# A change to a kernel

A Trainium2 kernel in raw Bass. Each change is traced through the code before it is run; then its result is given, and at the end why.

## The inputs

From the reference program:

~~~python
kernel_name = 'mk_flamingo_gated_d2_seqx_r8_9a874c'
~~~

The reference program's inputs, by name, type and shape:

~~~text
x: float32 [16, 64, 256]
ctx_512: float32 [16, 64, 64]
g_xattn: float32 [2]
g_ffn: float32 [2]
L0_ffn_wq_gate: int32 [704, 256]
L0_ffn_s_gate: float32 [704]
L0_ffn_wq_up: int32 [704, 256]
L0_ffn_s_up: float32 [704]
L0_ffn_wq_down: int32 [256, 704]
L0_ffn_s_down: float32 [256]
L1_xattn_Wc: float32 [256, 256]
L1_xattn_bc: float32 [256]
L1_ffn_gate_w: float32 [32, 256]
L1_ffn_w_gate_proj: float32 [32, 96, 256]
L1_ffn_w_up_proj: float32 [32, 96, 256]
L1_ffn_w_down_proj: float32 [32, 256, 96]
~~~

## The kernel

This version passes the check below. Parts that the changes do not touch are left out, as marked.

~~~python
from contextlib import ExitStack
import concourse.bass as bass
from concourse import mybir
ALU = mybir.AluOpType
ACT = mybir.ActivationFunctionType
AX = mybir.AxisListType
F32 = mybir.dt.float32
F32R = mybir.dt.float32r
I32 = mybir.dt.int32
P = 128
DM = 256
KC = DM // P
TT = 8
TOK = TT * P
HT = TT // 2
BATCH = 16
SEQ = 64
KEYS = 64
G = 4
BLK = 512
EXPERTS = 32
INNER = 96
TOPK = 8
EPQ = 4
CPQ = EPQ * INNER // P
QUADS = EXPERTS // EPQ
WPACK = 3 * DM
EPS = 1e-5
ZERO_POINT = 128.0
HIDDEN = 704
F0 = (HIDDEN + P - 1) // P
MC = EXPERTS * INNER // P
NEG = -3.0e38
VW = 72
VPAD = 80
RING = 3
SLOTS = 6
WRAW = 3
QP = 4
QT = TT // QP
QTOK = TOK // QP
PASS = tuple((q * F0, (q + 1) * F0) for q in range(QP)) + tuple((QP * F0 + h * MC, QP * F0 + (h + 1) * MC)
                                                              for h in range(2))
MOE0 = QP * F0
STEPS = MOE0 + 2 * MC
LOADS = F0 + 2 * MC
GB, UB, MASK = 0, 1, 7
DB = ((2, 2),) * QP + ((2, 3), (4, 5))
SB, PB, VB, MB = 4, 5, 6, 7
SB2 = 3
BACK = ((2, 3, 2, 3), (2, 3, 6, 0))
TWO = 12
X_TWO = 2
ALONE = 15
BESIDE = {0: (((0, 15),), ((0, 16),)), 1: (((0, 17),), ()), 2: (((0, 18),), ((0, 19),)), 3: (((0, 20),), ()),
          4: (((0, 21),), ()), 5: (((0, 22),), ()),
          6: (((0, 23),), ((0, 24),)), 7: (((0, 25),), ()), 8: (((0, 26),), ((0, 27),)), 9: (((0, 28),), ()),
          10: (((0, 29),), ()), 11: (((0, 30),), ()),
          12: (((0, 31),), ((0, 32),)), 13: (((0, 33),), ((0, 34),)), 14: (((1, 0),), ((0, 35),)),
          15: (((1, 1),), ((1, 2), (0, 36))), 16: (((1, 3),), ((1, 4), (0, 37))),
          17: (((1, 5),), ((1, 6), (0, 38))), 18: (((1, 7),), ((1, 8),)), 19: (((1, 9),), ((1, 10),)),
          20: (((1, 11),), ()), 21: (((1, 12),), ()), 22: (((1, 13),), ((1, 14),))}
BESIDE.update({s: ((), ((2, s - 28),)) for s in range(28, 45)})
START = {14: 0, 27: 1}
ROUTED = (22, 44)
BACK_AT = {7: 0, 13: 1, 19: 2, 25: 3}
PREP = 3
LAG = {"y": (4, 5), "project": (5, 6), "residual": (6, 7), "apply": (7, 8), "turn": (7, 9), "split": (8, 10),
       "logits": (8, 10)}
def due(stage, h, i):
    t, odd = divmod(i - LAG[stage][h], 2)
    return [] if odd or not 0 <= t < HT else [h * HT + t]
def beside(s, place):
    return BESIDE[s][place] if s in BESIDE else ()
def pass_of(s):
    return next(p for p, (a, b) in enumerate(PASS) if a <= s < b)
def first(s):
    return s == PASS[pass_of(s)][0]
def last(s):
    return s + 1 == PASS[pass_of(s)][1]
def tokens(p):
    return slice(p * QTOK, (p + 1) * QTOK) if p < QP else slice((p - QP) * BLK, (p - QP + 1) * BLK)
def tiles(p):
    return range(p * QT, (p + 1) * QT) if p < QP else range((p - QP) * HT, (p - QP + 1) * HT)
def backs(p):
    return p * QT if p < QP else TT + (p - QP) * HT
def width(s):
    return QTOK if s < MOE0 else BLK
def quad(s):
    return (s - PASS[pass_of(s)][0]) // CPQ
class Chain:
    def __init__(self, eng, sem):
        self.eng, self.sem, self.n = eng, sem, 0
    def mark(self, ins):
        ins.then_inc(self.sem, 1)
        self.n += 1
        return self.n
    def wait(self, value=None):
        self.eng.wait_ge(self.sem, self.n if value is None else value)
    def link(self, ins):
        self.mark(ins)
        self.wait()
class Attention:
    def __init__(self, layer, kv_heads, vbd, sb, sem):
        self.layer, self.hk = layer, kv_heads
        self.d = DM // G // kv_heads
        self.ns = kv_heads * KEYS
        self.npair = kv_heads // 2
        self.units = 4 if layer == 0 else 2
        self.total = self.units * TT
        self.scale = float(self.d) ** -0.5
        self.vbd = vbd
        n = f"a{layer}_"
        self.kmask = sb(n + "kmask", [P, kv_heads])
        self.k_ready = sem(n + "k_ready")
        self.v_ready = sem(n + "v_ready")
        self.ones_ready = sem(n + "ones_ready")
        self.mean_ready = sem(n + "mean_ready")
        self.mean2_ready = sem(n + "mean2_ready")
        self.var_ready = sem(n + "var_ready")
        self.pow_ready = sem(n + "pow_ready")
        self.rstd_ready = sem(n + "rstd_ready")
        self.xn_ready = sem(n + "xn_ready")
        self.qh_ready = sem(n + "qh_ready")
        self.q_split = sem(n + "q_split")
        self.q_transposed = sem(n + "q_transposed")
        self.q_ready = sem(n + "q_ready")
        self.scored = sem(n + "scored")
        self.sub_done = sem(n + "sub_done")
        self.p_ready = sem(n + "p_ready")
        self.pt_done = sem(n + "pt_done")
        self.pts_ready = sem(n + "pts_ready")
        self.av_done = sem(n + "av_done")
        self.y_done = sem(n + "y_done")
        self.x_done = sem(n + "x_done")
        self.xb_ready = sem(n + "xb_ready")
        self.yt_done = sem(n + "yt_done")
        self.yts_ready = sem(n + "yts_ready")
        self.proj_done = sem(n + "proj_done")
        self.var2_ready = sem(n + "var2_ready")
        self.pow2_ready = sem(n + "pow2_ready")
        self.rstd2_ready = sem(n + "rstd2_ready")
        self.xm_ready = sem(n + "xm_ready")
        self.xt_done = sem(n + "xt_done")
        self.xh_ready = sem(n + "xh_ready")
        self.xl_ready = sem(n + "xl_ready")
        self.chain = sem(n + "chain")
    def tile(self, n):
        return n // self.units
    def values_of(self, pair, b):
        at = (pair * BATCH + b) * VW
        return self.vbd[:, at:at + VW]
    def diagonal(self, half, start, step, n):
        size = BATCH * VW
        return self.vbd[half, start:start + self.npair * (size + step)].rearrange(
            "p (j r) -> p j r", r=size + step)[:, :, 0:size].rearrange("p j (b w) -> p j b w", w=VW)[:, :, :, 0:n]
    def part(self, n):
        u = n % self.units
        return (u // 2, [u % 2]) if self.layer == 0 else (u, [0, 1])
    def doubled(self, n):
        return self.layer == 0 and n < TWO
    def p_before(self, n):
        return n - 2 if self.layer == 0 and n <= TWO else n - 1
    def s_before(self, n):
        return n - 2 if self.layer == 0 else n - 1
    def s_bank(self, n):
        return SB2 if self.layer == 0 and n % 2 else SB
    def p_bank(self, n):
        return GB if self.doubled(n) and n % 2 else PB
    def v_bank(self, q):
        return UB if self.layer == 0 and 2 * q < TWO and q % 2 else VB
    def v_before(self, q):
        return q - 2 if self.layer == 0 and 2 * q <= TWO else q - 1
    def x_bank(self, t):
        if self.layer == 0:
            return DB[0][0] if t < X_TWO else MB
        return MB if t < HT else SB
    def m_bank(self, t):
        if self.layer == 0:
            return MB
        return SB2 if t < HT else PB
class Feed:
    def __init__(self, sem):
        n = "f_"
        self.w_loaded = [sem(n + f"w_loaded{i}") for i in range(WRAW)]
        self.wf_ready = sem(n + "wf_ready")
        self.wh_ready = sem(n + "wh_ready")
        self.w_split = sem(n + "w_split")
        self.g_done = sem(n + "g_done")
        self.u_done = sem(n + "u_done")
        self.s_ready = sem(n + "s_ready")
        self.sg_done = sem(n + "sg_done")
        self.m_done = sem(n + "m_done")
        self.h_full = sem(n + "h_full")
        self.hh_ready = sem(n + "hh_ready")
        self.h_split = sem(n + "h_split")
        self.dn_done = sem(n + "dn_done")
        self.ot_act = sem(n + "ot_act")
        self.ot_dve = sem(n + "ot_dve")
        self.back_done = sem(n + "back_done")
        self.x_done = sem(n + "x_done")
class Route:
    def __init__(self, sem):
        self.gw_split = sem("r_gw_split")
        self.logits_done = sem("r_logits_done")
        self.d_ready = sem("r_d_ready")
        self.e_ready = sem("r_e_ready")
        self.w_ready = sem("r_w_ready")
        self.wt_done = sem("r_wt_done")
        self.wt_hi = sem("r_wt_hi")
        self.wt_lo = sem("r_wt_lo")
        self.sel_loaded = sem("r_sel_loaded")
        self.sel_ready = sem("r_sel_ready")
        self.spread_done = sem("r_spread_done")
        self.chain = sem("r_chain")
def build(nc, x_in, ctx_t, ctx_in, g_xattn, g_ffn, w0, s_gate, s_up, s_down, wc_t, bc, gate_t, w1, ident_in,
          kmask0, kmask1, sel_in, out):
    with ExitStack() as stack:
        def sb(name, shape, dt=F32):
            return stack.enter_context(nc.sbuf_tensor(name, shape, dt))
        def sem(name):
            return stack.enter_context(nc.semaphore(name))
        kbd = sb("kbd", [P, RING, 2, 2, 512], F32R)
        vbd0 = sb("vbd0", [P, 4 * BATCH * VW + VPAD])
        vbd1 = sb("vbd1", [P, 2 * BATCH * VW + VPAD])
        A = [Attention(0, 8, vbd0, sb, sem), Attention(1, 4, vbd1, sb, sem)]
        F = Feed(sem)
        R = Route(sem)
        x = sb("x", [P, TT, DM])
        ident = sb("ident", [P, P])
        ctx_k = sb("ctx_k", [P, BATCH, KEYS])
        kh = sb("kh", [P, BATCH, KEYS], F32R)
        kl = sb("kl", [P, BATCH, KEYS])
        ctx_v = sb("ctx_v", [P, BATCH, 64])
        tg = sb("tg", [P, 4])
        sg = sb("sg", [P, F0])
        su = sb("su", [P, F0])
        sgh = sb("sgh", [P, F0])
        suh = sb("suh", [P, F0])
        sd = sb("sd", [P, KC])
        sdt = sb("sdt", [P, KC])
        wc = sb("wc", [P, KC, DM])
        bcb = sb("bcb", [P, DM])
        gw = sb("gw", [P, KC, EXPERTS])
        gwh = sb("gwh", [P, KC, EXPERTS], F32R)
        gwl = sb("gwl", [P, KC, EXPERTS], F32R)
        neghalf = sb("neghalf", [P, TT])
        one = sb("one", [P, 1])
        stats = sb("stats", [P, TT, 6])
        mv = sb("mv", [P, TT, 2])
        ve = sb("ve", [P, TT])
        rstd = sb("rstd", [P, TT])
        nmean = sb("nmean", [P, TT])
        nmr = sb("nmr", [P, TT])
        xn = sb("xn", [P, DM])
        stats2 = sb("stats2", [P, 6])
        mv2 = sb("mv2", [P, 2])
        ve2 = sb("ve2", [P, 1])
# ... lines 259 to 280 left out
        t_t = sb("t_t", [P, 2, BLK])
        h_t = sb("h_t", [P, 2, BLK])
        hh = sb("hh", [P, 2, BLK], F32R)
        hl = sb("hl", [P, 2, BLK], F32R)
        ot = sb("ot", [P, KC, BLK])
        lg = sb("lg", [P, HT, EXPERTS])
# ... lines 287 to 293 left out
        bank = [stack.enter_context(nc.psum_tensor(f"bank{i}", [P, 512], F32)) for i in range(8)]
# ... lines 295 to 313 left out
        def keys(ops, a, t, r, ready):
            b = slice(2 * t, 2 * t + 2)
            shape = [P, 2, a.hk, KEYS]
            part = kh[:].bitcast(F32) if r == 0 else kl[:]
            slot = (a.layer * TT + t) % RING
            return ops.tensor_tensor(kbd[:, slot, r, :, 0:a.ns].rearrange("p b (h t) -> p b h t", t=KEYS),
                                     part[:, b, :].unsqueeze(2).to_broadcast(shape),
                                     a.kmask[:].unsqueeze(1).unsqueeze(3).to_broadcast(shape), ALU.mult
                                     ).then_inc(ready, 1)
        def value_ones(eng, ops, a):
            for e in range(2):
                ops.memset(a.diagonal(slice(64 * e, 64 * e + 64), 64 + e, 2, 1), 1.0).then_inc(a.ones_ready, 1)
                eng.wait_ge(a.ones_ready, e + 1)
        @block.sync
        def _(sp):
# ... lines 329 to 344 left out
            def load(i):
                if i >= WRAW:
                    sp.wait_ge(F.wf_ready if i - WRAW < F0 else F.w_split, i - WRAW + 1)
                dst, src = (wrawi, w0[i:i + 1]) if i < F0 else (wraw, w1[(i - F0) % MC:(i - F0) % MC + 1])
                sp.dma_start(dst[:, i % WRAW, :], src.rearrange("a p n -> (a p) n")).then_inc(F.w_loaded[i % WRAW], 16)
# ... lines 350 to 356 left out
            sp.dma_start(sel_raw, sel_in).then_inc(R.sel_loaded, 16)
            def store(t0, t1):
                for t in range(t0, t1):
                    sp.wait_ge(F.x_done, TT + t + 1)
                    sp.dma_start(out_v[:, t, :], x[:, t, :]).then_inc(stored, 16)
# ... lines 362 to 368 left out
        def _(pool):
            ops = nc.gpsimd
            def power(a, t0, t1):
                pool.wait_ge(a.var_ready, t1)
                ops.tensor_tensor(rstd[:, t0:t1], ve[:, t0:t1], neghalf[:, 0:t1 - t0], ALU.pow
                                  ).then_inc(a.pow_ready, t1 - t0)
                pool.wait_ge(a.pow_ready, t1)
                pool.wait_ge(a.mean_ready, t1)
                ops.tensor_tensor(nmr[:, t0:t1], nmean[:, t0:t1], rstd[:, t0:t1], ALU.mult
                                  ).then_inc(a.rstd_ready, t1 - t0)
            def power2(a, t):
                pool.wait_ge(a.var2_ready, t + 1)
                if t:
                    pool.wait_ge(a.xm_ready, t)
                elif a.layer == 1:
                    pool.wait_ge(A[0].xm_ready, TT)
                ops.tensor_tensor(rstd2[:], ve2[:], neghalf[:, 0:1], ALU.pow).then_inc(a.pow2_ready, 1)
                pool.wait_ge(a.pow2_ready, t + 1)
                pool.wait_ge(a.mean2_ready, t + 1)
                ops.tensor_tensor(nmr2[:], nmean2[:], rstd2[:], ALU.mult).then_inc(a.rstd2_ready, 1)
            def q_split(a, t):
                src = xn[:].rearrange("p (g d) -> p g d", g=G)
                pool.wait_ge(a.xn_ready, t + 1)
                if t:
                    pool.wait_ge(a.q_transposed, t)
                elif a.layer == 1:
                    pool.wait_ge(A[0].q_transposed, TT)
                ops.tensor_tensor(qs[:, :, 0, :], src, one[:].unsqueeze(2).to_broadcast([P, G, 64]), ALU.mult
                                  ).then_inc(a.qh_ready, 1)
                pool.wait_ge(a.qh_ready, t + 1)
                ops.tensor_tensor(qs[:, :, 1, :], src, qs[:, :, 0, :].bitcast(F32), ALU.subtract
                                  ).then_inc(a.q_split, 1)
            def key_part(a, t, r):
                if a.layer == 1 and t == 0 and r == 0:
                    pool.wait_ge(w_const, 16 * 7)
                old = a.layer * TT + t - RING
                if old >= TT:
                    pool.wait_ge(A[1].scored, A[1].units * (old - TT + 1))
                elif old >= 0:
                    pool.wait_ge(A[0].scored, A[0].units * (old + 1))
                keys(ops, a, t, r, a.k_ready)
            def w_low(i):
                src = wf[:, i % 2, :] if i < F0 else wraw[:, i % WRAW, :]
                pool.wait_ge(F.wh_ready, i + 1)
                slot = (i if i < F0 else i - F0) % SLOTS
                ops.tensor_tensor(wl[:, slot, :], src, wh[:, slot, :].bitcast(F32), ALU.subtract
                                  ).then_inc(F.w_split, 1)
            def tick0(n):
                a, (t, u) = A[0], divmod(n, 4)
                if u == 0 and t + 2 < TT:
                    key_part(a, t + 2, 0)
                if n == 3:
                    pool.wait_ge(kh_ready, 2)
                    ops.tensor_tensor(kl[:, 8:BATCH], ctx_k[:, 8:BATCH], kh[:, 8:BATCH].bitcast(F32), ALU.subtract
                                      ).then_inc(kl_ready, 1)
                if u == 1 and t + 2 < TT:
                    power(a, t + 2, t + 3)
                    if n == 9:
                        pool.wait_ge(kl_ready, 3)
                    key_part(a, t + 2, 1)
                if u == 2 and 0 <= t - 1 < TT:
                    pool.wait_ge(a.y_done, 2 * t)
                    ops.tensor_tensor(x[:, t - 1, :], x[:, t - 1, :], yt[:, (t - 1) % 2, :], ALU.add).then_inc(a.x_done, 1)
                if u == 3 and 0 <= t - 1 < TT:
                    power2(a, t - 1)
                if u == 3 and t + 2 < TT:
                    q_split(a, t + 2)
                if t == TT - 1 and u in (1, 3):
                    for r in range(2):
                        key_part(A[1], u // 2, r)
                if n == 12:
                    pool.wait_ge(scales_ready, 1)
                    ops.tensor_tensor(suh[:], sgh[:], su[:], ALU.mult).then_inc(suh_ready, 1)
                if n >= 4 and (n - 4) % 3 == 0 and (n - 4) // 3 < F0:
                    w_low((n - 4) // 3)
            def tick1(h, i):
                a, (t, u), t0 = A[1], divmod(i, 2), h * HT
                for b in due("residual", h, i):
                    power2(a, b)
                if u == 0 and t + 2 < HT:
                    q_split(a, t0 + t + 2)
                if u == 0 and 0 <= t - 2 < HT:
                    b = t0 + t - 2
                    if b >= 2:
                        pool.wait_ge(a.x_done, b - 1)
                    ops.tensor_tensor(xb[:, b % 2, :], x[:, b, :], bcb[:], ALU.add).then_inc(a.xb_ready, 1)
                if u == 1 and t < HT and t0 + t + 2 < TT:
                    for r in range(2):
                        key_part(a, t0 + t + 2, r)
            def tick(k, n):
                tick0(n) if k == 0 else tick1(k - 1, n)
            half = 4 * BATCH * VW // 2
            ops.memset(vbd0[:, half:], 0.0).then_inc(v_zeroed[0], 1)
            ops.memset(one[:], 1.0).then_inc(neg_ready, 1)
            ops.memset(neghalf[:], -0.5).then_inc(neg_ready, 1)
            pool.wait_ge(kh_ready, 1)
            ops.tensor_tensor(kl[:, 0:4], ctx_k[:, 0:4], kh[:, 0:4].bitcast(F32), ALU.subtract).then_inc(kl_ready, 1)
            pool.wait_ge(neg_ready, 2)
            power(A[0], 0, 2)
            q_split(A[0], 0)
            q_split(A[0], 1)
            pool.wait_ge(kl_ready, 1)
            pool.wait_ge(m_loaded, 16)
            for r in range(2):
                key_part(A[0], 1, r)
            pool.wait_ge(v_zeroed[0], 2)
            value_ones(pool, ops, A[0])
            pool.wait_ge(kh_ready, 2)
            ops.tensor_tensor(kl[:, 4:8], ctx_k[:, 4:8], kh[:, 4:8].bitcast(F32), ALU.subtract).then_inc(kl_ready, 1)
            pool.wait_ge(kl_ready, 2)
            for n in range(ALONE + 1):
                tick0(n)
            for s in range(STEPS):
                if s in START:
                    tick1(START[s], 0)
                for k, n in beside(s, 0):
                    tick(k, n + 1)
                m = s - MOE0 + PREP - 1
                if 0 <= m < 2 * MC:
                    pool.wait_ge(F.h_split, s)
                    w_low(F0 + m)
                for k, n in beside(s, 1):
                    tick(k, n + 1)
                if s == 6:
                    ops.memset(vbd1[:], 0.0).then_inc(v_zeroed[1], 1)
                    pool.wait_ge(v_zeroed[1], 1)
                    value_ones(pool, ops, A[1])
                if s + 2 in START:
                    pool.wait_ge(bcb_ready, 1)
                    t = START[s + 2] * HT
                    power(A[1], t, t + 2)
                    q_split(A[1], t)
                if s + 1 in START:
                    t = START[s + 1] * HT
                    power(A[1], t + 2, t + 4)
                    q_split(A[1], t + 1)
        @block.scalar
        def _(act):
            def copy(dst, src, scale=1.0):
                return nc.scalar.activation(dst, src, ACT.Copy, scale=scale)
            def values(a):
                act.wait_ge(v_zeroed[a.layer], 2 - a.layer)
                for e in range(2):
                    half = slice(64 * e, 64 * e + 64)
                    copy(a.diagonal(half, e * a.d, 2 * a.d, a.d),
                         ctx_v[half].rearrange("p b (j r) -> p j b r", r=2 * a.d)[:, :, :, e * a.d:(e + 1) * a.d],
                         tg[half, 0:1] if a.layer == 0 else 1.0).then_inc(a.v_ready, 1)
            def q_copy(a, t):
                act.wait_ge(a.q_transposed, t + 1)
                if t >= 2:
                    act.wait_ge(a.scored, a.units * (t - 1))
                elif a.layer == 1:
                    act.wait_ge(A[0].scored, A[0].total)
                copy(qt[:, t % 2], bank[a.m_bank(t)][:].rearrange("p (g b s) -> p b g s", b=2, s=SEQ)
                     ).then_inc(a.q_ready, 1)
            def layer_norm(a, t):
                act.wait_ge(a.rstd_ready, t + 1)
                if t:
                    act.wait_ge(a.q_split, t)
                elif a.layer == 1:
                    act.wait_ge(A[0].q_split, TT)
                nc.scalar.activation(xn[:].rearrange("p (g h d) -> p h g d", g=G, d=a.d),
                                     x[:, t, :].rearrange("p (h g d) -> p h g d", g=G, d=a.d), ACT.Identity,
                                     bias=nmr[:, t:t + 1], scale=rstd[:, t:t + 1]).then_inc(a.xn_ready, 1)
            def next_apply(a, t):
                act.wait_ge(a.rstd2_ready, t + 1)
                if t:
                    act.wait_ge(a.xt_done, t)
                elif a.layer == 1:
                    act.wait_ge(A[0].xt_done, TT)
                nc.scalar.activation(xm[:], x[:, t, :], ACT.Identity, bias=nmr2[:], scale=rstd2[:]
                                     ).then_inc(a.xm_ready, 1)
            def scales():
                act.wait_ge(w_const, 16 * 7)
                act.wait_ge(tanh_ready, 1)
                copy(sgh[:], sg[:], 0.5).then_inc(scales_ready, 1)
                copy(sdt[:], sd[:], tg[:, 2:3]).then_inc(sdt_ready, 1)
                copy(bcb[:], bcb[:], tg[:, 1:2]).then_inc(bcb_ready, 1)
            def exp(a, n):
                act.wait_ge(a.sub_done, n + 1)
                if n >= 2:
                    act.wait_ge(a.pt_done, n - 1)
                elif a.layer == 1:
                    act.wait_ge(A[0].pt_done, A[0].total)
                nc.scalar.activation(pt[:, n % 2, :], dt_[:, n % 2, :], ACT.Exp, scale=a.scale).then_inc(a.p_ready, 1)
            def pt_copy(a, n):
                act.wait_ge(a.pt_done, n + 1)
                if n >= 2:
                    act.wait_ge(a.av_done, n - 1)
                elif a.layer == 1:
                    act.wait_ge(A[0].av_done, A[0].total)
                for j in (0, 2):
                    copy(pts[:, n % 2, j:j + 2, :], bank[a.p_bank(n)][:, j * P:(j + 2) * P].rearrange(
                        "p (j c) -> p j c", c=P)).then_inc(a.pts_ready, 1)
            def yt_copy(t):
                a = A[1]
                act.wait_ge(a.yt_done, t + 1)
                if t:
                    act.wait_ge(a.proj_done, t)
                copy(yts[:], bank[a.m_bank(t)][:, 0:DM].rearrange("p (k c) -> p k c", c=P)).then_inc(a.yts_ready, 1)
            def x_high(a, t):
                act.wait_ge(a.xt_done, t + 1)
                if a.layer == 1:
                    act.wait_ge(F.u_done, PASS[t // QT][1])
                copy(xh[:, :, t * P:(t + 1) * P], bank[a.x_bank(t)][:, 0:DM].rearrange("p (k c) -> p k c", c=P)
                     ).then_inc(a.xh_ready, 1)
            def w_float(i):
                act.wait_ge(F.w_loaded[i % WRAW], 16 * (i // WRAW + 1))
                if i >= 2:
                    act.wait_ge(F.w_split, i - 1)
                nc.scalar.activation(wf[:, i % 2, :], wrawi[:, i % WRAW, :], ACT.Copy, bias=-ZERO_POINT
                                     ).then_inc(F.wf_ready, 1)
            def w_high(i):
                if i < F0:
                    act.wait_ge(F.wf_ready, i + 1)
                    src, slot = wf[:, i % 2, :], i
                else:
                    act.wait_ge(F.w_loaded[i % WRAW], 16 * (i // WRAW + 1))
                    act.wait_ge(F.dn_done, i + 1)
                    src, slot = wraw[:, i % WRAW, :], (i - F0) % SLOTS
                copy(wh[:, slot, :], src).then_inc(F.wh_ready, 1)
            def tick0(n):
                a, (t, u) = A[0], divmod(n, 4)
                if u == 3 and t + 1 < TT:
                    q_copy(a, t + 1)
                if u == 2 and 0 <= t - 2 < TT:
                    x_high(a, t - 2)
                if 0 <= n - 1 < a.total:
                    pt_copy(a, n - 1)
                if n < a.total:
                    exp(a, n)
                if 2 <= n < 2 + 3 * F0 and (n - 2) % 3 == 0:
                    w_float((n - 2) // 3)
                if 3 <= n < 3 + 3 * F0 and (n - 3) % 3 == 0:
                    w_high((n - 3) // 3)
                if u == 0 and 0 <= t - 2 < TT:
                    next_apply(a, t - 2)
                if u == 3 and t + 2 < TT:
                    layer_norm(a, t + 2)
                if n == 10:
                    scales()
                if n == 12:
                    act.wait_ge(R.sel_loaded, 16)
                    copy(sel[:], sel_raw).then_inc(R.sel_ready, 1)
                if n == 27:
                    values(A[1])
            def tick1(h, i):
                a, (t, u), t0, n = A[1], divmod(i, 2), h * HT, h * HT * 2 + i
                if u == 1 and t + 1 < HT:
                    q_copy(a, t0 + t + 1)
                for b in due("project", h, i):
                    yt_copy(b)
                for b in due("split", h, i):
                    x_high(a, b)
                if 0 <= i - 1 < 2 * HT:
                    pt_copy(a, n - 1)
                if i < 2 * HT:
                    exp(a, n)
                for b in due("apply", h, i):
                    next_apply(a, b)
                if u == 0 and t + 2 < HT:
                    layer_norm(a, t0 + t + 2)
            def tick(k, n):
                tick0(n) if k == 0 else tick1(k - 1, n)
            def gate(s):
                c, w = s % F0, width(s)
                act.wait_ge(F.g_done, s + 1)
                if s >= 2:
                    act.wait_ge(F.sg_done, s - 1)
                nc.scalar.activation(s_t[:, s % 2, 0:w], bank[GB][:, 0:w], ACT.Tanh,
                                     scale=sgh[:, c:c + 1] if s < MOE0 else 0.5).then_inc(F.s_ready, 1)
            def round_h(s):
                w = width(s)
                if s < MOE0:
                    act.wait_ge(F.m_done, s + 1)
                else:
                    act.wait_ge(F.h_full, s - MOE0 + 1)
                if s >= 2:
                    act.wait_ge(F.dn_done, s - 1)
                copy(hh[:, s % 2, 0:w], h_t[:, s % 2, 0:w]).then_inc(F.hh_ready, 1)
            def take_out(p):
                act.wait_ge(F.dn_done, PASS[p][1])
                if p:
                    act.wait_ge(F.back_done, backs(p))
                if p < QP:
                    act.wait_ge(R.sel_ready, 1)
                    act.wait_ge(sdt_ready, 1)
                    for h in range(KC):
                        copy(ot[:, h, 0:QTOK], bank[DB[p][h]][:, h * QTOK:(h + 1) * QTOK], sdt[:, h:h + 1]
                             ).then_inc(F.ot_act, 1)
                else:
                    copy(ot[:, 0, :], bank[DB[p][0]][:], tg[:, 3:4]).then_inc(F.ot_act, 1)
            def route_exp(h):
                act.wait_ge(R.d_ready, h + 1)
                nc.scalar.activation(ew[:], ew[:], ACT.Exp).then_inc(R.e_ready, 1)
            def route_high(h):
                act.wait_ge(R.wt_done, h + 1)
                copy(wts[0:EXPERTS, h, :], bank[PB][0:EXPERTS, :]).then_inc(R.wt_hi, 1)
# ... lines 667 to 707 left out
        def _(dve):
            ops = nc.vector
            chains = [Chain(dve, a.chain) for a in A]
            routing = Chain(dve, R.chain)
            def ln_stats(a, t0, t1):
                c = chains[a.layer]
                for t in range(t0, t1):
                    done = c.mark(ops.bn_stats(stats[:, t, :], x[:, t, :]))
                c.wait(done)
                for t in range(t0, t1):
                    done = c.mark(ops.bn_aggr(mv[:, t, :], stats[:, t, :]))
                c.wait(done)
                ops.tensor_scalar(nmean[:, t0:t1].unsqueeze(2), mv[:, t0:t1, 0:1], -1.0, None, ALU.mult
                                  ).then_inc(a.mean_ready, t1 - t0)
                ops.tensor_scalar(ve[:, t0:t1].unsqueeze(2), mv[:, t0:t1, 1:2], EPS, None, ALU.add
                                  ).then_inc(a.var_ready, t1 - t0)
            def maximum(a, n):
                dve.wait_ge(a.scored, n + 1)
                s = bank[a.s_bank(n)][:].rearrange("p (h t) -> p h t", t=KEYS)
                return chains[a.layer].mark(ops.reduce_max(mx[:, n % 2, :], s, AX.X))
            def shift(a, n, done):
                chains[a.layer].wait(done)
                if n >= 2:
                    dve.wait_ge(a.p_ready, n - 1)
                elif a.layer == 1:
                    dve.wait_ge(A[0].p_ready, A[0].total)
                ops.tensor_tensor(dt_[:, n % 2, :].rearrange("p (h t) -> p h t", t=KEYS),
                                  bank[a.s_bank(n)][:].rearrange("p (h t) -> p h t", t=KEYS),
                                  mx[:, n % 2, :].unsqueeze(2).to_broadcast([P, 8, KEYS]), ALU.subtract
                                  ).then_inc(a.sub_done, 1)
            def normalise(a, t, b2):
# ... lines 739 to 754 left out
            def residual(t):
                a = A[1]
                dve.wait_ge(a.xb_ready, t + 1)
                dve.wait_ge(a.proj_done, t + 1)
                ops.scalar_tensor_tensor(x[:, t, :], bank[a.m_bank(t)][:, 0:DM], tg[:, 1:2], xb[:, t % 2, :],
                                         ALU.mult, ALU.add).then_inc(a.x_done, 1)
            def next_stats(a, t):
                c = chains[a.layer]
                dve.wait_ge(a.x_done, t + 1)
                c.link(ops.bn_stats(stats2[:], x[:, t, :]))
                c.link(ops.bn_aggr(mv2[:], stats2[:]))
                if t:
                    dve.wait_ge(a.rstd2_ready, t)
                elif a.layer == 1:
                    dve.wait_ge(A[0].rstd2_ready, TT)
                ops.tensor_scalar(nmean2[:], mv2[:, 0:1], -1.0, None, ALU.mult).then_inc(a.mean2_ready, 1)
                ops.tensor_scalar(ve2[:], mv2[:, 1:2], EPS, None, ALU.add).then_inc(a.var2_ready, 1)
            def x_low(a, t):
                dve.wait_ge(a.xh_ready, t + 1)
                tok = slice(t * P, (t + 1) * P)
                ops.tensor_tensor(xl[:, :, tok], bank[a.x_bank(t)][:, 0:DM].rearrange("p (k c) -> p k c", c=P),
                                  xh[:, :, tok].bitcast(F32), ALU.subtract).then_inc(a.xl_ready, 1)
            def tick0(n):
                a, (t, u) = A[0], divmod(n, 4)
                if n < a.total:
                    done = maximum(a, n)
                if n < TWO:
                    shift(a, n, done)
                if u == 0 and 0 <= t - 1 < TT:
                    normalise(a, t - 1, 0)
                if u == 1 and t + 2 < TT:
                    if t == 0:
                        dve.wait_ge(x_loaded[1], 16)
                    ln_stats(a, t + 2, t + 3)
                if u == 2 and 0 <= t - 1 < TT:
                    normalise(a, t - 1, 1)
                if u == 2 and 0 <= t - 2 < TT:
                    x_low(a, t - 2)
                if u == 3 and 0 <= t - 1 < TT:
                    next_stats(a, t - 1)
                if TWO <= n < a.total:
                    shift(a, n, done)
                if n == 26:
                    ops.tensor_copy(gwh[:], gw[:]).then_inc(R.gw_split, 1)
                    dve.wait_ge(R.gw_split, 1)
                    ops.tensor_tensor(gwl[:], gw[:], gwh[:].bitcast(F32), ALU.subtract).then_inc(R.gw_split, 1)
            def tick1(h, i):
                a, (t, u), t0, n = A[1], divmod(i, 2), h * HT, h * HT * 2 + i
                if i < 2 * HT:
                    done = maximum(a, n)
                for b in due("residual", h, i):
                    residual(b)
                if 0 <= i - 3 < 2 * HT:
                    normalise(a, (n - 3) // 2, (n - 3) % 2)
                for b in due("residual", h, i):
                    next_stats(a, b)
                for b in due("split", h, i):
                    x_low(a, b)
                if i < 2 * HT:
                    shift(a, n, done)
            def tick(k, n):
                tick0(n) if k == 0 else tick1(k - 1, n)
            def gate(s):
                k, w = s % 2, width(s)
                dve.wait_ge(F.s_ready, s + 1)
                ops.scalar_tensor_tensor(t_t[:, k, 0:w], s_t[:, k, 0:w], 1.0, bank[GB][:, 0:w], ALU.add, ALU.mult
                                         ).then_inc(F.sg_done, 1)
            def multiply(s):
                k, w = s % 2, width(s)
                dve.wait_ge(F.u_done, s + 1)
                dve.wait_ge(F.sg_done, s + 1)
                if s < MOE0:
                    c = s % F0
                    dve.wait_ge(suh_ready, 1)
                    ops.scalar_tensor_tensor(h_t[:, k, 0:w], bank[UB][:, 0:w], suh[:, c:c + 1], t_t[:, k, 0:w],
                                             ALU.mult, ALU.mult).then_inc(F.m_done, 1)
                else:
                    ops.tensor_tensor(t_t[:, k, :], bank[UB][:], t_t[:, k, :], ALU.mult).then_inc(F.m_done, 1)
            def weigh(s):
                k = s % 2
                dve.wait_ge(F.m_done, s + 1)
                dve.wait_ge(R.spread_done, (pass_of(s) - QP) * QUADS + quad(s) + 1)
                ops.tensor_tensor(h_t[:, k, :], bank[MASK][:], t_t[:, k, :], ALU.mult).then_inc(F.h_full, 1)
            def split_h(s):
                k, w = s % 2, width(s)
                dve.wait_ge(F.hh_ready, s + 1)
                ops.tensor_tensor(hl[:, k, 0:w], h_t[:, k, 0:w], hh[:, k, 0:w].bitcast(F32), ALU.subtract
                                  ).then_inc(F.h_split, 1)
            def take_out(p):
                dve.wait_ge(F.dn_done, PASS[p][1])
                dve.wait_ge(F.back_done, backs(p))
                ops.tensor_scalar(ot[:, 1, :], bank[DB[p][1]][:], tg[:, 3:4], None, ALU.mult).then_inc(F.ot_dve, 1)
            def add_quarter(p):
                t0, t1 = p * QT, (p + 1) * QT
                dve.wait_ge(F.back_done, t1)
                ops.tensor_tensor(x[:, t0:t1, :], bank[DB[p][0]][:].rearrange("p (t d) -> p t d", d=DM),
                                  x[:, t0:t1, :], ALU.add).then_inc(F.x_done, QT)
            def add_tile(p, t):
                tile = tiles(p)[t]
                dve.wait_ge(F.back_done, backs(p) + t + 1)
                ops.tensor_tensor(x[:, tile, :], bank[BACK[p - QP][t]][:, 0:DM], x[:, tile, :], ALU.add).then_inc(F.x_done, 1)
            def route(h):
                dve.wait_ge(R.logits_done, h + 1)
                if h:
                    dve.wait_ge(R.wt_done, h)
                routing.link(ops.tensor_copy(lg[:], bank[A[1].m_bank(h * HT)][:, 3 * P:4 * P].rearrange(
                    "p (t e) -> p t e", e=EXPERTS)))
                for t in range(HT):
                    done = routing.mark(ops.max(top[:, t, :], lg[:, t, :]))
                routing.wait(done)
                ops.tensor_tensor(ew[:], lg[:], top[:, :, 0:1].to_broadcast([P, HT, EXPERTS]), ALU.subtract
                                  ).then_inc(R.d_ready, 1)
                for t in range(HT):
                    done = routing.mark(ops.match_replace(rep[:, t, :], top[:, t, :], lg[:, t, :], NEG))
                routing.wait(done)
                routing.link(ops.tensor_tensor(rep[:], rep[:], lg[:], ALU.not_equal))
            def route_norm(h):
                dve.wait_ge(R.e_ready, h + 1)
                routing.link(ops.tensor_tensor(ew[:], ew[:], rep[:], ALU.mult))
                routing.link(ops.reduce_sum(esum[:], ew[:], AX.X))
                routing.link(ops.reciprocal(esum[:], esum[:]))
                ops.scalar_tensor_tensor(ew[:], ew[:], 0.5, esum[:].unsqueeze(2).to_broadcast([P, HT, EXPERTS]),
                                         ALU.mult, ALU.mult).then_inc(R.w_ready, 1)
            def route_low(h):
                dve.wait_ge(R.wt_hi, h + 1)
                ops.tensor_tensor(wts[EXPERTS:2 * EXPERTS, h, :], bank[PB][0:EXPERTS, :],
                                  wts[0:EXPERTS, h, :].bitcast(F32), ALU.subtract).then_inc(R.wt_lo, 1)
            ops.memset(vbd0[:, 0:4 * BATCH * VW // 2], 0.0).then_inc(v_zeroed[0], 1)
            dve.wait_ge(x_loaded[0], 16)
            ln_stats(A[0], 0, 2)
            dve.wait_ge(m_loaded, 16)
            dve.wait_ge(kh_ready, 1)
            keys(ops, A[0], 0, 0, k0_ready)
            dve.wait_ge(kl_ready, 1)
            keys(ops, A[0], 0, 1, k0_ready)
            for n in range(ALONE + 1):
                tick0(n)
            for s in range(STEPS):
                if s:
                    split_h(s - 1)
                if s - 2 in ROUTED:
                    route_low(ROUTED.index(s - 2))
                if s in START:
                    tick1(START[s], 0)
                for k, n in beside(s, 0):
                    tick(k, n + 1)
                if s in BACK_AT:
                    add_quarter(BACK_AT[s])
                gate(s)
                multiply(s)
                if s >= MOE0:
                    weigh(s)
                if s - 1 in ROUTED:
                    route_norm(ROUTED.index(s - 1))
                for k, n in beside(s, 1):
                    tick(k, n + 1)
                if s == PASS[QP + 1][0]:
                    take_out(QP)
                if 0 <= s - PASS[QP + 1][0] - 1 < HT:
                    add_tile(QP, s - PASS[QP + 1][0] - 1)
                if s in BACK_AT:
                    dve.wait_ge(F.x_done, backs(BACK_AT[s] + 1))
                    ln_stats(A[1], backs(BACK_AT[s]), backs(BACK_AT[s] + 1))
                if s in ROUTED:
                    route(ROUTED.index(s))
            split_h(STEPS - 1)
            take_out(QP + 1)
            for t in range(HT):
                add_tile(QP + 1, t)
        @block.tensor
        def _(pe):
            def q_transposes(a, t):
                pe.wait_ge(a.q_split, t + 1)
                if t:
                    pe.wait_ge(a.q_ready, t)
                if a.layer == 0 and t - 3 >= X_TWO:
                    pe.wait_ge(a.xl_ready, t - 2)
                if a.layer == 1 and t == 0:
                    pe.wait_ge(A[0].sub_done, A[0].total)
                if a.layer == 1 and t > HT:
                    pe.wait_ge(a.pts_ready, 2 * (2 * t - 2))
                for g in range(G):
                    done = nc.tensor.transpose(bank[a.m_bank(t)][:, g * P:(g + 1) * P],
                                               qs[:, g, :, :].rearrange("p r d -> p (r d)").bitcast(F32), ident[:])
                done.then_inc(a.q_transposed, 1)
            def scores(a, n):
                t = a.tile(n)
                if n % a.units == 0:
                    if a.layer == 0:
                        pe.wait_ge(a.k_ready if t else k0_ready, 2 * t if t else 2)
                    else:
                        pe.wait_ge(a.k_ready, 2 * (t + 1))
                    pe.wait_ge(a.q_ready, t + 1)
                if a.s_before(n) >= 0:
                    pe.wait_ge(a.sub_done, a.s_before(n) + 1)
                elif a.layer == 1:
                    pe.wait_ge(A[0].sub_done, A[0].total)
                b2, gps = a.part(n)
                slot = (a.layer * TT + t) % RING
                for i, gp in enumerate(gps):
# ... lines 955 to 977 left out
            def values(a, n):
                b2, gps = a.part(n)
                t = a.tile(n)
# ... lines 981 to 995 left out
            def y_transposes(t):
                a = A[1]
                pe.wait_ge(a.y_done, 2 * (t + 1))
                if t % HT:
                    pe.wait_ge(a.x_done, t)
                pe.wait_ge(a.q_ready, (t // HT + 1) * HT)
                if t >= HT:
                    pe.wait_ge(a.pts_ready, 2 * min(2 * t + 5, a.total))
                for k in range(KC):
                    done = nc.tensor.transpose(bank[a.m_bank(t)][:, k * P:(k + 1) * P], yt[:, t % 2, k * P:(k + 1) * P],
                                               ident[:])
                done.then_inc(a.yt_done, 1)
            def project(t):
                a = A[1]
                pe.wait_ge(a.yts_ready, t + 1)
                if t >= HT:
                    pe.wait_ge(a.pts_ready, 2 * min(2 * t + 6, a.total))
                for k in range(KC):
                    done = nc.tensor.matmul(bank[a.m_bank(t)][:, 0:DM], yts[:, k, :], wc[:, k, :], start=(k == 0),
                                            stop=(k == KC - 1))
                done.then_inc(a.proj_done, 1)
# ... lines 1017 to 1048 left out
            def tick0(n):
                a, (t, u) = A[0], divmod(n, 4)
                if u == 2 and t + 1 < TT:
                    q_transposes(a, t + 1)
                if u == 1 and 0 <= t - 2 < TT:
                    x_transposes(a, t - 2)
                if n + 1 < a.total:
                    scores(a, n + 1)
                if 0 <= n - 2 < a.total:
                    values(a, n - 2)
                if n < a.total:
                    p_transposes(a, n)
            def tick1(h, i):
                a, (t, u), t0, n = A[1], divmod(i, 2), h * HT, h * HT * 2 + i
                if u == 0 and t + 1 < HT:
                    q_transposes(a, t0 + t + 1)
                for b in due("logits", h, i):
                    logits(b)
                for b in due("project", h, i):
                    project(b)
                if h == 1:
                    for b in due("y", h, i):
                        y_transposes(b)
                for b in due("turn", h, i):
                    x_transposes(a, b)
                if i + 1 < 2 * HT:
                    scores(a, n + 1)
                if 0 <= i - 2 < 2 * HT:
                    values(a, n - 2)
                if i < 2 * HT:
                    p_transposes(a, n)
                if h == 0:
                    for b in due("y", h, i):
                        y_transposes(b)
            def tick(k, n):
                tick0(n) if k == 0 else tick1(k - 1, n)
            def product(o, w_sl, slot, rh, rl, first, stop, reopened=False):
                nc.tensor.matmul(o, wh[:, slot, w_sl], rh, start=first, stop=False, skip_group_check=reopened)
                nc.tensor.matmul(o, wh[:, slot, w_sl], rl, start=False, stop=False, skip_group_check=reopened)
                return nc.tensor.matmul(o, wl[:, slot, w_sl], rh, start=False, stop=stop, skip_group_check=reopened)
            def slot_of(s):
                return (s % F0 if s < MOE0 else s - MOE0) % SLOTS
            def gate(s):
                p = pass_of(s)
                if s < F0:
                    pe.wait_ge(F.w_split, s + 1)
                elif s >= MOE0:
                    pe.wait_ge(F.w_split, s - MOE0 + F0 + 1)
                if first(s):
                    pe.wait_ge(A[p // QP].xl_ready, (p + 1) * QT if p < QP else (p - QP + 1) * HT)
                if s == 0:
                    pe.wait_ge(A[0].pts_ready, 2 * TWO)
                else:
                    pe.wait_ge(F.sg_done, s)
                tok = tokens(p)
                for h in range(KC):
                    done = product(bank[GB][:, 0:width(s)], slice(h * P, (h + 1) * P), slot_of(s), xh[:, h, tok],
                                   xl[:, h, tok], h == 0, h == KC - 1)
                done.then_inc(F.g_done, 1)
            def up(s):
                if s == 0:
                    pe.wait_ge(A[0].y_done, TWO // 2)
                else:
                    pe.wait_ge(F.m_done, s)
                tok = tokens(pass_of(s))
                for h in range(KC):
                    done = product(bank[UB][:, 0:width(s)], slice(DM + h * P, DM + (h + 1) * P), slot_of(s),
                                   xh[:, h, tok], xl[:, h, tok], h == 0, h == KC - 1)
                done.then_inc(F.u_done, 1)
            def down(s):
                p, k, w = pass_of(s), s % 2, width(s)
                pe.wait_ge(F.h_split, s + 1)
                if first(s) and 0 < p <= QP:
                    pe.wait_ge(F.x_done, backs(p))
                if first(s) and p == QP:
                    pe.wait_ge(R.d_ready, 1)
                if first(s) and p == QP + 1:
                    pe.wait_ge(A[1].xl_ready, TT)
                    pe.wait_ge(R.wt_lo, 2)
                for h in range(KC):
                    at = h * QTOK if p < QP else 0
                    done = product(bank[DB[p][h]][:, at:at + w], slice(2 * DM + h * P, 2 * DM + (h + 1) * P),
                                   slot_of(s), hh[:, k, 0:w], hl[:, k, 0:w], first(s) and (h == 0 or p >= QP), last(s),
                                   reopened=True)
                    if h == 0 and s + 1 >= MOE0 and s + 1 < STEPS and quad(s + 1) * CPQ == s + 1 - PASS[pass_of(s + 1)][0]:
                        spread(s + 1)
                done.then_inc(F.dn_done, 1)
            def back_quarter(p):
                pe.wait_ge(F.ot_act, KC * (p + 1))
                for t in range(QT):
                    for h in range(KC):
                        done = nc.tensor.transpose(bank[DB[p][0]][:, t * DM + h * P:t * DM + (h + 1) * P],
                                                   ot[:, h, t * P:(t + 1) * P], ident[:])
                done.then_inc(F.back_done, QT)
            def back_tile(p, t):
                pe.wait_ge(F.ot_act, KC * QP + p - QP + 1)
                pe.wait_ge(F.ot_dve, p - QP + 1)
                if t >= 2 or p > QP:
                    pe.wait_ge(F.x_done, backs(p) + t - 1 if p == QP else backs(p))
                for h in range(KC):
                    done = nc.tensor.transpose(bank[BACK[p - QP][t]][:, h * P:(h + 1) * P], ot[:, h, t * P:(t + 1) * P],
                                               ident[:])
                done.then_inc(F.back_done, 1)
            def route_transposes(h):
                pe.wait_ge(R.w_ready, h + 1)
                for t in range(HT):
                    done = nc.tensor.transpose(bank[PB][0:EXPERTS, t * P:(t + 1) * P], ew[:, t, :], ident[:])
                done.then_inc(R.wt_done, 1)
            def spread(s):
                h = pass_of(s) - QP
                if quad(s) == 0:
                    pe.wait_ge(R.sel_ready, 1)
                    pe.wait_ge(R.wt_lo, h + 1)
                if s > MOE0:
                    pe.wait_ge(F.h_full, s - MOE0)
                nc.tensor.matmul(bank[MASK][:], sel[:, quad(s) * P:(quad(s) + 1) * P], wts[:, h, :], start=True,
                                 stop=True).then_inc(R.spread_done, 1)
            pe.wait_ge(i_loaded, 16)
            q_transposes(A[0], 0)
            scores(A[0], 0)
            for n in range(ALONE):
                tick0(n)
            for s in range(STEPS):
                gate(s)
                if s in START:
                    scores(A[1], START[s] * 2 * HT)
                if s in BACK_AT:
                    back_quarter(BACK_AT[s])
                if 0 <= s - PASS[QP + 1][0] - 1 < HT:
                    back_tile(QP, s - PASS[QP + 1][0] - 1)
                for k, n in beside(s, 0):
                    tick(k, n)
                up(s)
# ... lines 1182 to 1192 left out
def kernel(x, ctx_512, g_xattn, g_ffn, L0_ffn_wq_gate, L0_ffn_s_gate, L0_ffn_wq_up, L0_ffn_s_up, L0_ffn_wq_down,
# ... lines 1194 to 1199 left out
    A = np.asarray
    def halves(rows, n):
        return rows.reshape(n, P, KC, P).transpose(0, 3, 2, 1).reshape(n, P, DM)
    def own_rows(heads):
        return np.tile(np.repeat(np.eye(heads, dtype=np.float32), 64 // heads, axis=0), (2, 1))
# ... lines 1205 to 1211 left out
    def rows(w):
        return w.reshape(EXPERTS // EPQ, EPQ, CPQ, 32, DM).transpose(0, 2, 1, 3, 4).reshape(MC * P, DM)
# ... lines 1214 to 1216 left out
    ins = {
# ... lines 1218 to 1233 left out
        "sel_in": np.tile(np.repeat(np.eye(EXPERTS, dtype=np.float32), 32, axis=1), (2, 1)),
# ... lines 1235 to 1237 left out
    for name, a in ins.items():
        a = np.ascontiguousarray(a)
        arrays[name] = a
        args.append(nc.dram_tensor(name, a.shape, mb.dt.from_np(a.dtype), kind="ExternalInput").ap())
    args.append(nc.dram_tensor("out", (TOK, DM), F32, kind="ExternalOutput").ap())
# ... lines 1243 to 1246 left out
~~~

## The check

Each version is built for the chip and then run in the instruction-level simulator with its race detector on. The run must end, and the outputs must be finite and agree with the reference within bounds. A version can fail by a data race, a semaphore race, a deadlock, NaN or inf, wrong values, a read of memory that it has not written, or a refusal by the build. The simulator fills memory that was never written with NaN and refuses most reads of bytes that still belong to an earlier tile.

## Change 1, to the kernel above

~~~diff
--- before.py
+++ after.py
@@ -65,6 +65,7 @@
 ROUTED = (22, 44)
 BACK_AT = {7: 0, 13: 1, 19: 2, 25: 3}
 PREP = 3
+POOL_H = range(28, 45)
 LAG = {"y": (4, 5), "project": (5, 6), "residual": (6, 7), "apply": (7, 8), "turn": (7, 9), "split": (8, 10),
        "logits": (8, 10)}
 def due(stage, h, i):
@@ -72,6 +73,9 @@
     return [] if odd or not 0 <= t < HT else [h * HT + t]
 def beside(s, place):
     return BESIDE[s][place] if s in BESIDE else ()
+def h_splits(s):
+    on_pool = sum(k <= s for k in POOL_H)
+    return s + 1 - on_pool, on_pool
 def pass_of(s):
     return next(p for p, (a, b) in enumerate(PASS) if a <= s < b)
 def first(s):
@@ -194,6 +198,7 @@
         self.h_full = sem(n + "h_full")
         self.hh_ready = sem(n + "hh_ready")
         self.h_split = sem(n + "h_split")
+        self.h_split_pool = sem(n + "h_split_pool")
         self.dn_done = sem(n + "dn_done")
         self.ot_act = sem(n + "ot_act")
         self.ot_dve = sem(n + "ot_dve")
@@ -483,9 +488,15 @@
                     tick1(START[s], 0)
                 for k, n in beside(s, 0):
                     tick(k, n + 1)
+                if s - 1 in POOL_H:
+                    k = (s - 1) % 2
+                    pool.wait_ge(F.hh_ready, s)
+                    ops.tensor_tensor(hl[:, k, :], h_t[:, k, :], hh[:, k, :].bitcast(F32), ALU.subtract
+                                      ).then_inc(F.h_split_pool, 1)
                 m = s - MOE0 + PREP - 1
                 if 0 <= m < 2 * MC:
-                    pool.wait_ge(F.h_split, s)
+                    if s - 1 not in POOL_H:
+                        pool.wait_ge(F.h_split, h_splits(s - 1)[0])
                     w_low(F0 + m)
                 for k, n in beside(s, 1):
                     tick(k, n + 1)
@@ -890,7 +901,7 @@
             for n in range(ALONE + 1):
                 tick0(n)
             for s in range(STEPS):
-                if s:
+                if s and s - 1 not in POOL_H:
                     split_h(s - 1)
                 if s - 2 in ROUTED:
                     route_low(ROUTED.index(s - 2))
@@ -1117,7 +1128,10 @@
                 done.then_inc(F.u_done, 1)
             def down(s):
                 p, k, w = pass_of(s), s % 2, width(s)
-                pe.wait_ge(F.h_split, s + 1)
+                if s in POOL_H:
+                    pe.wait_ge(F.h_split_pool, h_splits(s)[1])
+                else:
+                    pe.wait_ge(F.h_split, h_splits(s)[0])
                 if first(s) and 0 < p <= QP:
                     pe.wait_ge(F.x_done, backs(p))
                 if first(s) and p == QP:
~~~

### Trace

1. The hunks in order.
 - `POOL_H = range(28, 45)`: 17 steps, all in pass 4 (steps 24 to 47).
 - `h_splits(s)`: splits the count of steps 0..s between two semaphores.
 - `h_split_pool`: one new semaphore.
 - Pool loop: a subtract of step s-1 into `hl[:, k, :]`, reading `h_t` and `hh`. The `h_split` wait before `w_low` becomes conditional.
 - DVE loop: `split_h(s - 1)` is skipped for those steps.
 - PE `down(s)`: waits on one of the two semaphores.

2. Constants: F0=6, MC=24, MOE0=24, STEPS=72, CPQ=3. `hl`, `hh` and `h_t` have two slots, each 512 wide. All three are SBUF, so Pool may access them. `hl` is F32R and its bytes come from a subtract of F32 operands, the same form as `w_low`. The width is BLK for every step 28..44, so the full slice `[:, k, :]` equals the old `0:w`.

3. Counts. For s=21, `h_splits` gives (22, 0), the old value. For s=27 it gives (28, 0). For s=28 it gives (28, 1) and `down(28)` waits for pool count 1. For s=36 the pool count is 9, for s=44 it is 17. For s=45 it gives (29, 17): DVE has made 28 increments by step 27 and the next comes from `split_h(45)`. For s=71 it gives (55, 17), and DVE makes 72-17=55. Each semaphore is incremented by one engine only. The counts agree.

4. Is `h_t` written before Pool reads it? For step 28 Pool waits `hh_ready` 29, posted by `round_h(28)` after `h_full` 5, posted by `weigh(28)`. The read of both `h_t` and `hh` is covered.

5. Can Pool overwrite `hl[:, 0]` while `down(26)` reads it? `round_h(28)` waits `dn_done` 27, so `down(26)` has completed. At the return to DVE, `split_h(45)` waits `hh_ready` 46, and `round_h(45)` waited `dn_done` 44, which is `down(43)`. Slot 1 is free there as well.

6. Can the source change under Pool? `hh[:, 0]` is rewritten by `round_h(30)` after `dn_done` 29, and `down(28)` waited for Pool. `h_t[:, 0]` is rewritten by `weigh(30)`, after `m_done` 31 and hence `u_done` 31. If `down(28)` precedes `up(30)` on PE, the pool wait is inherited, since matmuls complete in program order as the Trainium skill states under "TensorE: Matmul & The Clock Gate". The call of `down` is in the left-out lines after `up(s)`. At quad starts such as 30, `spread(30)` inside `down(29)` also orders it. `down(s-1)` in iteration s is the reading that the start of DVE's iteration supports.

7. Does dropping the `h_split` wait expose `wl`? At s=29, m=7 and the slot is 1, last used by step 25. The subtract just before waits `hh_ready` 29, so `dn_done` 27 and `down(26)` are complete. That covers step 25. At s=45, m=23 and the last user is step 41; `hh_ready` 45 implies `down(42)`. At s=46 the wait is `h_split` 29, which implies `down(43)`. The slot reuse stays ordered.

8. Next question: what does Pool do ahead of each split, now that PE depends on it? `BESIDE[s] = ((), ((2, s-28),))`, and Pool runs `tick(k, n + 1)`, so at the end of iteration s it runs `tick1(1, s-27)`. PE has printed `tick(k, n)` for place 0; for place 1 the same form gives `tick1(1, s-28)`.
 - Iteration 27: `tick1(1, 0)` runs from START and calls `q_split(6)`, waiting `q_transposed` 6. PE makes that with `q_transposes(5)` in tick 0, iteration 28. `down(27)` still depends on DVE, so PE gets there.
 - Iteration 28: `tick1(1, 1)` does `key_part(6)`, waiting `scored` 8, already met.
 - Iteration 29: split of step 28, `w_low`, then `tick1(1, 2)`. Here u=0, t=1, so `q_split(a, 7)` runs.

9. `q_split(a, 7)` contains `if t: pool.wait_ge(a.q_transposed, t)`, that is 7. The seventh increment is `q_transposes(a, 6)`. On PE that is `if u == 0 and t + 1 < HT` with t0=4, t=1: tick i=2. PE's tick 2 is the entry `(2, 2)`, which is `BESIDE[30]`, place 1. So Pool, still in iteration 29, is held until PE's place-1 tick of iteration 30.

10. Pool's split of step 29 is in iteration 30, behind that held `q_split(7)`. `down(29)` waits `h_split_pool` 2, which only that split supplies. If PE's iteration 30 runs `gate(30)`, `up(30)`, `down(29)` and then tick 2, the cycle closes: `down(29)` waits for the split of 29, the split waits in Pool's queue behind `q_split(7)`, `q_split(7)` waits for `q_transposes(6)`, and that is behind `down(29)` on PE. Before the change `down(29)` needed only DVE's `split_h(29)`, so Pool's lag of one step was harmless; `w_low` has two steps of slack (m=8, made at s=30, is used by `gate(32)`).

11. Does any printed line settle the order of `down(s-1)` and the place-1 tick? The lines after `up(s)` are left out. If the tick came first, Pool would be released and this cycle would not form. DVE's `weigh(s)` needs `spread(s)` inside `down(s-1)` before its own place-1 tick; `route_norm(1)` also follows `weigh(45)`, so `route_transposes(1)` must come after `down(44)`. This matches the sequence gate, place 0, up, down, place 1, though it does not prove it.

12. Remaining Pool ticks. Tick 3 does `key_part(7)`: `scored` 10, from PE tick 0, met. Tick 7 does `power2(4)`, needing `var2_ready` 5 from DVE tick 7 in iteration 34, which needs `project(4)` in PE tick 6, iteration 34. The split of 34 comes later, for iteration 35, so no cycle. Tick 8 needs `x_done` 5, from DVE tick 7. Tick 9 needs `xm_ready` 5 from ACT's tick 8. Only `q_split(7)` looks one PE tick ahead within the range.

13. Weighing: data and counts hold on the printed lines. The one dangerous link is Pool's in-order queue, with `q_split(7)` ahead of the split of step 29. With `down` before the place-1 tick, the likelier arrangement, the run stops at step 30 on every schedule. Forecast: a deadlock, with the unseen PE order as the remaining doubt.

Verdict before the run: it deadlocks (chance of passing: 32 in 100).

### Result

The version deadlocked.

~~~text
DeadlockException: Deadlock detected!
simulate(): machine quiescent with 34 timeline(s) still parked — deadlock:
  core 0 I-104: parked on SemWait { wait: SyncWait { sync_type: semaphore, id: 171, ant_name: Some("f_w_split"), wait_mode: sem_ge_imm, wait_value: Some(15), wait_reg: None }, receive_overhead_ns: 0 }
  core 0 I-1457: parked on SemWait { wait: SyncWait { sync_type: semaphore, id: 177, ant_name: Some("f_h_full"), wait_mode: sem_ge_imm, wait_value: Some(7), wait_reg: None }, receive_overhead_ns: 4 }
  core 0 I-2766: parked on SemWait { wait: SyncWait { sync_type: semaphore, id: 196, ant_name: Some("r_spread_done"), wait_mode: sem_ge_imm, wait_value: Some(3), wait_reg: None }, receive_overhead_ns: 7 }
  core 0 I-4915: parked on SemWait { wait: SyncWait { sync_type: semaphore, id: 180, ant_name: Some("f_h_split_pool"), wait_mode: sem_ge_imm, wait_value: Some(2), wait_reg: None }, receive_overhead_ns: 29 }
[cut]
~~~

## Trying a fix

Steps 9 and 10 hold. `down(29)` is parked on `f_h_split_pool` 2; `f_w_split` 15 missing puts Pool past `w_low(13)`, in `q_split(7)`; `r_spread_done` 3 and `f_h_full` 7 belong to step 30. Pool must split step s before its place-1 tick of iteration s.

~~~diff
--- before.py
+++ after.py
@@ -489,9 +489,4 @@
                 for k, n in beside(s, 0):
                     tick(k, n + 1)
-                if s - 1 in POOL_H:
-                    k = (s - 1) % 2
-                    pool.wait_ge(F.hh_ready, s)
-                    ops.tensor_tensor(hl[:, k, :], h_t[:, k, :], hh[:, k, :].bitcast(F32), ALU.subtract
-                                      ).then_inc(F.h_split_pool, 1)
                 m = s - MOE0 + PREP - 1
                 if 0 <= m < 2 * MC:
@@ -499,4 +494,9 @@
                         pool.wait_ge(F.h_split, h_splits(s - 1)[0])
                     w_low(F0 + m)
+                if s in POOL_H:
+                    k = s % 2
+                    pool.wait_ge(F.hh_ready, s + 1)
+                    ops.tensor_tensor(hl[:, k, :], h_t[:, k, :], hh[:, k, :].bitcast(F32), ALU.subtract
+                                      ).then_inc(F.h_split_pool, 1)
                 for k, n in beside(s, 1):
                     tick(k, n + 1)
~~~

`down(29)` now needs only a split that stands ahead of `q_split(7)`, so PE can reach tick 2 and release it. Counts and buffer guards stay the same; `w_low` follows the previous step's split. The new risk is Pool's tick now waiting for `round_h(s)`: the left-out ACT order could close another cycle, but the printed ticks show no ACT tick that needs Pool's tick of the same number. A pass is likely. Chance of passing: 85 in 100.

The patched version passed the check.

The run confirms that the moved split breaks the cycle; the patched version was not run on a chip. The fault is cured, and all 17 splits stay on Pool. The same move puts each of them, not only that of step 29, ahead of Pool's place-1 tick, so those ticks now wait for `round_h(s)`, which gives up some of Pool's freedom to run ahead. The left-out ACT order named as a risk did no harm.

## Why change 1 failed

The deciding rule comes from the code: a Pool step that now feeds `down` may not stand behind a wait that only a later PE tick meets. Before the change DVE's `split_h(29)` fed `down(29)`, so Pool could wait in `q_split(7)` without holding PE.

A chip would hang too (not run): the Trainium skill's PSUM page calls the GpSimdE queue strict FIFO, and the semaphore cycle is in the program.

The trace in hindsight. Step 9 decided the case by placing `q_transposes(a, 6)` in PE's tick of iteration 30, and step 10 drew the cycle from it.

Step 11 is false where it says "`weigh(s)` needs `spread(s)` inside `down(s-1)`" for every s. `spread` is issued only at quad starts, every third step; `weigh(31)` again needs only `spread_done` 3. The cases used, 30 and 45, are quad starts.

Steps 6, 10 and 11 leaned on the left-out PE order after `up(s)`. The deadlock settles that doubt: `down(29)` stands before the place-1 tick of iteration 30. The patched version keeps that order on PE and passes.

To carry over. When work feeding another engine moves to a queue with slack, such as Pool here, check each wait queued ahead of it: its producer must not stand behind the instruction that awaits the moved work. Compare the tick offsets of the two engines, here `tick(k, n + 1)` on Pool against `tick(k, n)` on PE.
